# A change to a kernel

A Trainium2 kernel in raw Bass. Each change is traced through the code before it is run; then its result is given, and at the end why.

## The inputs

From the reference program:

~~~python
kernel_name = 'mk_adaln_d2_jaxref_r8_1da97c'
~~~

The reference program's inputs, by name, type and shape:

~~~text
L0_attn_x: float32 [8, 256, 128]
L0_attn_Wq: float32 [128, 128]
L0_attn_bq: float32 [128]
L0_attn_Wk: float32 [128, 128]
L0_attn_bk: float32 [128]
L0_attn_Wv: float32 [128, 128]
L0_attn_bv: float32 [128]
L0_attn_Wo: float32 [128, 128]
L0_attn_bo: float32 [128]
L0_ffn_router_w: float32 [16, 128]
L0_ffn_gate_up_proj: float32 [16, 128, 256]
L0_ffn_down_proj: float32 [16, 128, 128]
L0_ffn_shared_gate_w: float32 [512, 128]
L0_ffn_shared_up_w: float32 [512, 128]
L0_ffn_shared_down_w: float32 [128, 512]
L0_c: float32 [8, 128]
L0_wmod: float32 [128, 768]
L1_attn_W_Q: float32 [128, 128]
L1_attn_W_K: float32 [128, 128]
L1_attn_W_V: float32 [128, 128]
L1_attn_W_O: float32 [128, 128]
L1_ffn_w_gate: float32 [352, 128]
L1_ffn_w_up: float32 [352, 128]
L1_ffn_w_down: float32 [128, 352]
L1_c: float32 [8, 128]
L1_wmod: float32 [128, 768]
~~~

## The kernel

This version passes the check below. Parts that the changes do not touch are left out, as marked.

~~~python
from contextlib import ExitStack
import concourse.bass as bass
from concourse import mybir
ALU = mybir.AluOpType
ACT = mybir.ActivationFunctionType
AX_X = mybir.AxisListType.X
F32 = mybir.dt.float32
BF16 = mybir.dt.bfloat16
I32 = mybir.dt.int32
U32 = mybir.dt.uint32
ds = bass.ds
P = 128
NB, SEQ = 8, 256
TPB = SEQ // P
NT = NB * TPB
TOK = NB * SEQ
H, DH = 16, 8
HH = H // 2
# ... lines 19 to 22 left out
KNAT = 96
BLK = 32
NBLK = SEQ // BLK
# ... lines 26 to 29 left out
E, F = 16, 128
SF = 512
FT = SF // P
CAP = 32
SLOTS = CAP * P
W1 = 352
QB = 16
W1B = W1 // QB
ARENA = 25200
MAGIC = 1.5 * 2.0 ** 23
SA, CA, GA, SB, CB, GB = range(6)
def build(nc, x_in, ct_in, wmod_in, wattn0_in, bcol_in, brow_in, wattn1_in, router_in, wsh_in, wshd_in,
          wgu_in, wdn_in, ffn_up_in, ffn_down_in, out, stop=None, probe=None):
    with ExitStack() as ctx:
        def sb(name, shape, dt=F32):
            return ctx.enter_context(nc.sbuf_tensor(name, shape, dt))
        def sem(name):
            return ctx.enter_context(nc.semaphore(name))
# ... lines 48 to 50 left out
        bc = sb("bc", [P, NB, 4, P])
# ... lines 52 to 58 left out
        ident = sb("ident", [P, P])
# ... lines 60 to 68 left out
        w_gu = weights[:, 1552:1552 + 2 * E * F].rearrange("p (n f) -> p n f", n=E)
        w_dn = weights[:, 5648:5648 + E * F].rearrange("p (n e) -> p n e", n=E)
        zeros = sb("zeros", [P, 512])
        arena = sb("arena", [P, ARENA])
        class Region:
            def __init__(self):
                self.at = 0
            def take(self, n, dt=F32):
                words = n if dt in (F32, I32, U32) else (n + 1) // 2
                a = arena[:, self.at:self.at + words]
                self.at += words
                assert self.at <= ARENA, self.at
                return a if dt == F32 else a.bitcast(dt)
        ps = ctx.enter_context(nc.psum_tensor("ps", [P, 8, 512], F32))
# ... lines 83 to 88 left out
        slot_dram = nc.dram_tensor("slots", (SLOTS, P), F32).ap()
        y_dram = nc.dram_tensor("slot_results", (SLOTS, P), F32).ap()
# ... lines 91 to 114 left out
        shT = [r.take(512) for _ in range(FT)]
        sh_silu = [r.take(512) for _ in range(2)]
        et = lambda dt=F32: r.take(E * NT, dt).rearrange("p (e t) -> p e t", e=E)
        logit, is_top, tie, rank_in, total, upto, slot_of, picked = (et() for _ in range(8))
        onehot = et()
        onehotb = et(BF16)
        by_low = r.take(E)
        not_first = et()
        ones_e = r.take(E)
        tri = r.take(P, BF16)
        ones = r.take(P, BF16)
        top, low, score, pos = (r.take(NT) for _ in range(4))
        pos_i = r.take(NT, I32)
        part_tiles, tiles, end, start, start_slot = (r.take(E) for _ in range(5))
        tile_no = r.take(CAP * E).rearrange("p (i e) -> p i e", i=CAP)
        tile_no_i = r.take(CAP * E, I32).rearrange("p (i e) -> p i e", i=CAP)
# ... lines 131 to 137 stand in the diff
            return {**named, **{n + "0": start.get(n, 0) for n in named}}
        s_in = sems("in", "x ct wmod attn bias")
        s_id = sem("ident_made")
        s_half = sem("half_set")
        s_silu = sem("c_silu")
        mod = [sems(f"mod{i}", "spread col_mm col_read bc_mm bc_read done step") for i in range(2)]
        scb = h[:, 0:NB, :]
        ln = [sems("ln", "stat fold root xn xn_free bank_free")]
        for i, xn_end in ((1, NT), (2, 2 * NT + 1), (3, 3 * NT + 1)):
            ln.append(sems("ln", stat=NT * i, fold=7 * i, root=i, xn=xn_end, xn_free=(NB + 2) * ((i + 1) // 2),
                            bank_free=(NB + 2) * ((i + 1) // 2)))
        def act_mod_silu(act):
            act.wait_ge(s_in["ct"], 16)
            act.activation(sc[:], ct[:], ACT.Silu).then_inc(s_silu, 1)
        def dve_mod_spread(dve, L):
# ... lines 153 to 155 left out
            dve.tensor_copy(scb, sc[:, L, :].unsqueeze(2).to_broadcast([P, NB, P])).then_inc(m["spread"], 1)
        def pe_mod(pe, L):
# ... lines 158 to 160 left out
            for n, kind in enumerate((SA, CA)):
                mm = pe.matmul(ps_m[:, n * NB:(n + 1) * NB], wmod[:, L, kind, :], sc[:, L, :], start=True, stop=True)
            mm.then_inc(m["col_mm"], 1)
# ... lines 164 to 168 left out
        def act_mod(act, L):
            m = mod[L]
            if L:
                act.wait_ge(moe["added"], 3)
            act.wait_ge(m["col_mm"], 1)
            act.activation(modc[:, L, SA, :], ps_m[:, 0:NB], ACT.Copy).then_inc(m["col_read"], 1)
            act.activation(modc[:, L, CA, :], ps_m[:, NB:2 * NB], ACT.Copy, bias=1.0).then_inc(m["col_read"], 1)
# ... lines 176 to 191 left out
                dve.scalar_tensor_tensor(t1, g, -1.0, g, ALU.mult, ALU.max).then_inc(m["step"], 1)
                dve.tensor_scalar(t2, g, 0.0, 2.0, ALU.is_ge, ALU.mult).then_inc(m["step"], 1)
                dve.wait_ge(m["step"], n + 2)
                dve.tensor_scalar(t1, t1, 0.25, None, ALU.max).then_inc(m["step"], 1)
                dve.wait_ge(m["step"], n + 3)
                dve.scalar_tensor_tensor(g, t2, 1.0, t1, ALU.subtract, ALU.mult).then_inc(m["step"], 1)
# ... lines 198 to 242 left out
        def act_ln_modulate(act, s, L):
            act.wait_ge(mod[L]["col_read"], 2)
            act.sem_inc(s["bank_free"], 2)
            with act.Fori(0, NB // 2) as i:
                for p in range(2):
                    b = 2 * i + p
                    act.wait_ge(s["xn_free"], s["xn_free0"] + b + 3)
                    act.activation(hT[:, ds(b * SEQ, SEQ)], ps_nat[p][:, 0:SEQ], ACT.Identity,
                                   bias=modc[:, L, SA, ds(b, 1)],
                                   scale=modc[:, L, CA, ds(b, 1)]).then_inc(s["bank_free"], 1)
# ... lines 253 to 302 left out
        def pe_project_v(pe, s, L, src):
            for t in range(NT):
                if t % 4 == 0 and t >= 8:
                    pe.wait_ge(s["v_read"], s["v_read0"] + t // 4 - 1)
                mm = pe.matmul(ps_nat[t // 4 % 2][:, t % 4 * P:(t % 4 + 1) * P], src[:, t * P:(t + 1) * P],
# ... lines 308 to 320 left out
        class Att:
            def __init__(self, L):
                self.L = L
                self.slots = 8 if L == 0 else 4
                self.hs = self.slots // 2
                self.nat = 2 * self.slots
                self.keys = SEQ if L == 0 else P
                if L:
                    return
                self.s = sems("att", "qk_free qk_mm full_free part_free part0 part1 rest1 v_mm v_read "
                                  "nat_mm nat_read max_hi max_lo t_mm exp pv o_read misc_mm misc_read den "
                                  "y_added v_aug v_zero rows_zero consts")
                for n in ("stored", "stack", "rows"):
                    made["att"][n] = [[sem(f"att_{n}{i}{j}") for j in range(2)] for i in range(2)]
                self.s = sems("att", stored=(0, 0))
# ... lines 336 to 341 left out
            def plain(self, n):
                per = self.nat // 4
# ... lines 344 to 367 left out
        def pe_plain(pe, a, b, p, k, n):
# ... lines 369 to 376 left out
            for c, hd in enumerate(heads):
                k0 = 0 if a.L == 0 else qt * P
                mm = pe.matmul(ps_nat[n % 2][:, c * w:(c + 1) * w], stack_q[p][0:KNAT, hd, qt * P:(qt + 1) * P],
                               stack_k[p][0:KNAT, hd, k0:k0 + w], start=True, stop=True)
            mm.then_inc(s["nat_mm"], 1)
        def pe_scores(pe, a, b, p, k, u):
# ... lines 383 to 390 left out
            for c, (hd, kt, q0, nq) in enumerate(units):
                mm = pe.matmul(ps_t[u % 2][:, c * w:(c + 1) * w], stack_k[p][:, hd, kt * P:(kt + 1) * P],
                               stack_q[p][:, hd, q0:q0 + nq], start=True, stop=True)
            mm.then_inc(s["t_mm"], 1)
        def pe_values(pe, a, b, p, u):
# ... lines 396 to 403 left out
            for c, (hd, kt, q0, nq) in enumerate(units):
                jj, cc = divmod(hd - HH * hf, 4)
                mm = pe.matmul(ps_pv[32 * cc:32 * cc + 32, jj * SEQ + q0:jj * SEQ + q0 + nq],
# ... lines 407 to 409 left out
        def pe_max_T(pe, a, b, hf):
# ... lines 411 to 414 left out
            for qt in range(TPB):
                mm = pe.transpose(m_b[0:2 * HH, qt * P:(qt + 1) * P],
                                  mx_hl[hf][:, qt].rearrange("p a h -> p (a h)"), identb[:])
            mm.then_inc(s["misc_mm"], 1)
        def pe_o_T(pe, a, b, hf):
# ... lines 420 to 422 left out
            for qt in range(TPB):
                for jj in range(2):
                    mm = pe.transpose(ps_m[:, (2 * qt + jj) * P:(2 * qt + jj + 1) * P],
                                      o_sb[hf][:, jj * SEQ + qt * P:jj * SEQ + (qt + 1) * P], ident[:])
            mm.then_inc(s["misc_mm"], 1)
        def pe_on_T(pe, a, b):
            s = a.s
            pe.wait_ge(s["misc_read"], s["misc_read0"] + a.misc(b, "on"))
            for qt in range(TPB):
                mm = pe.transpose(ps_m[:, qt * P:(qt + 1) * P], o_nat[:, qt, :], ident[:])
            mm.then_inc(s["misc_mm"], 1)
        def pe_out(pe, a, b):
            s = a.s
            pe.wait_ge(s["misc_read"], s["misc_read0"] + a.misc(b, "wo"))
            for qt in range(TPB):
                mm = pe.matmul(ps_m[:, qt * P:(qt + 1) * P], oT[:, qt * P:(qt + 1) * P], wattn[a.L][:, 3, :],
# ... lines 439 to 482 left out
        def dve_max(dve, a, b, n):
            s = a.s
            hf, qt, heads = a.plain(n)
            per = a.nat // 4
# ... lines 487 to 692 left out
        def sp_iteration(sp, a, b, p, last=False, tail=False):
# ... lines 694 to 700 left out
        def sp_attention(sp, a):
            s = a.s
            for side in range(2):
                for turn in range(2):
                    sp.wait_ge(s["stored"][side][turn], s["stored0"][side] + (96, 160)[side])
            for b in range(2):
                for hf in range(2):
                    sp_stack(sp, a, b, b, hf)
            sp_rows(sp, a, 0, 0, 0)
            sp_iteration(sp, a, 0, 0)
            with sp.Fori(0, (NB - 4) // 2) as i:
                sp_iteration(sp, a, 2 * i + 1, 1)
                sp_iteration(sp, a, 2 * i + 2, 0)
            sp_iteration(sp, a, NB - 3, 1)
            sp_iteration(sp, a, NB - 2, 0, tail=True)
            sp_iteration(sp, a, NB - 1, 1, last=True, tail=True)
# ... lines 717 to 724 stand in the diff
                dve.tensor_scalar(h[:, ds(t, 1), :].rearrange("p a e -> p (a e)"),
                                  x[:, ds(t, 1), :].rearrange("p a e -> p (a e)"),
                                  lnt[:, 1, ds(t, 1)], lnt[:, 7, ds(t, 1)], ALU.subtract, ALU.mult).then_inc(s["xn"], 1)
            dve.wait_ge(s["xn"], s["xn0"] + NT)
            hb = h[:].rearrange("p (b t) e -> p b t e", b=NB)
            spread = lambda kind: bc[:, :, kind, :].unsqueeze(2).to_broadcast([P, NB, TPB, P])
            dve.tensor_tensor(hb, hb, spread(2), ALU.mult).then_inc(s["xn"], 1)
            dve.wait_ge(s["xn"], s["xn0"] + NT + 1)
            dve.tensor_tensor(hb, hb, spread(1), ALU.add).then_inc(ready, 1)
        def pe_h_transpose(pe):
            pe.wait_ge(moe["h_ready"], 1)
            for t in range(NT):
                if t % 4 == 0 and t >= 8:
                    pe.wait_ge(moe["hT"], t // 4 - 1)
                tr = pe.transpose(ps_nat[t // 4 % 2][:, t % 4 * P:(t % 4 + 1) * P], h[:, t, :], ident[:])
                if t % 4 == 3:
                    tr.then_inc(moe["hT_bank"], 1)
        def act_hT_out(act):
            for g in range(4):
                act.wait_ge(moe["hT_bank"], g + 1)
                act.activation(hT[:, g * 512:(g + 1) * 512], ps_nat[g % 2], ACT.Copy).then_inc(moe["hT"], 1)
        def pool_moe_constants(pool):
# ... lines 747 to 751 left out
            pool.iota(tile_no_i, pattern=[[1, CAP], [0, E]], base=0, channel_multiplier=0).then_inc(m["consts"], 1)
            pool.iota(expert[:, 0:E], pattern=[[-1, E]], base=E, channel_multiplier=0).then_inc(m["consts"], 1)
# ... lines 754 to 758 left out
            pool.tensor_copy(by_low, expert[:, 0:E]).then_inc(m["consts"], 1)
        MOE_CONSTS = 10
        def pe_router(pe):
            pe.wait_ge(moe["hT"], 4)
            pe.wait_ge(moe["weights"], 16 * 5)
            for t in range(NT):
                mm = pe.matmul(ps_nat[0][:, t * E:(t + 1) * E], hT[:, t * P:(t + 1) * P], w_router,
                               start=True, stop=True)
            mm.then_inc(moe["logit_mm"], 1)
        def dve_pick(dve):
            m, te = moe, lambda a: a.rearrange("p e t -> p t e")
            dve.wait_ge(m["logit_mm"], 1)
            dve.tensor_copy(te(logit), ps_nat[0][:, 0:NT * E].rearrange("p (t e) -> p t e", t=NT)).then_inc(m["router"], 1)
# ... lines 772 to 782 left out
            dve.tensor_tensor(onehot, weight, low.unsqueeze(1).to_broadcast([P, E, NT]), ALU.is_equal).then_inc(m["router"], 1)
            dve.wait_ge(m["router"], 6)
            dve.tensor_copy(onehotb, onehot).then_inc(m["onehot"], 1)
        def act_score(act):
            act.wait_ge(moe["router"], 2)
            act.activation(score, top, ACT.Sigmoid).then_inc(moe["score"], 1)
        def pe_count(pe):
            pe.wait_ge(moe["onehot"], 1)
            flat = onehotb.rearrange("p e t -> p (e t)")
            pe.matmul(ps_nat[1][:, 0:E * NT], tri, flat, start=True, stop=True)
            pe.matmul(ps_nat[1][:, 256:256 + E * NT], ones, flat, start=True, stop=True).then_inc(moe["count_mm"], 1)
        def dve_scale(dve):
            m = moe
            dve.wait_ge(m["score"], 1)
            dve.tensor_tensor(h_scaled, h[:], score.unsqueeze(2).to_broadcast([P, NT, P]), ALU.mult).then_inc(m["scaled"], 1)
        def dve_slots(dve):
            m = moe
            n = [6]
            def step(ins):
                n[0] += 1
                ins.then_inc(m["router"], 1)
                dve.wait_ge(m["router"], n[0])
# ... lines 805 to 811 left out
            step(dve.tensor_scalar(tiles, part_tiles, MAGIC, MAGIC, ALU.add, ALU.subtract))
            step(dve.tensor_tensor_scan(end, ones_e, tiles, 0.0, ALU.mult, ALU.add))
            step(dve.tensor_tensor(start, end, tiles, ALU.subtract))
            step(dve.tensor_scalar(start_slot, start, float(P), None, ALU.mult))
            step(dve.tensor_tensor(rank_in, v(ps_nat[1][:, 0:256]), upto, ALU.add))
            step(dve.tensor_tensor(rank_in, rank_in, total, ALU.subtract))
            step(dve.tensor_tensor(slot_of, rank_in, start_slot.unsqueeze(2).to_broadcast([P, E, NT]), ALU.add))
            step(dve.tensor_tensor(picked, slot_of, onehot, ALU.mult))
            step(dve.tensor_reduce(pos, picked.rearrange("p e t -> p t e"), AX_X, ALU.add))
            dve.tensor_copy(pos_i, pos).then_inc(m["pos"], 1)
            step(dve.tensor_tensor(past, end.unsqueeze(1).to_broadcast([P, CAP, E]), tile_no, ALU.is_le))
            step(dve.tensor_reduce(expert_f, past, AX_X, ALU.add))
            step(dve.tensor_scalar(expert_c, expert_f, E - 1.0, None, ALU.min))
            dve.tensor_copy(expert, expert_c).then_inc(m["expert"], 1)
        def pool_scatter(pool):
            m = moe
            pool.wait_ge(m["pos"], 1)
            pool.wait_ge(m["scaled"], 1)
            pool.wait_ge(m["zeroed"], 16 * 8)
            for t in range(NT):
                pool.indirect_dma_start(slot_dram, bass.IndirectOffsetOnAxis(ap=pos_i[:, t:t + 1], axis=0),
# ... lines 833 to 840 stand in the diff
        def dve_moe_add(dve):
            m = moe
            dve.wait_ge(m["sh_out"], 5)
            dve.wait_ge(m["gathered"], 16 * NT)
            n = 0
            g4 = gathered.rearrange("p (b t) e -> p b t e", b=NB)
            for out_, a, b_ in ((gathered, gathered, shared),
                                (g4, g4, bc[:, :, 3, :].unsqueeze(2).to_broadcast([P, NB, TPB, P])),
                                (x[:], x[:], gathered)):
                n += 1
                dve.tensor_tensor(out_, a, b_, ALU.mult if n == 2 else ALU.add).then_inc(m["added"], 1)
                dve.wait_ge(m["added"], n)
        def pe_shared(pe):
            m = moe
            pe.sem_inc(m["up_read"], 2)
            pe.sem_inc(m["down_mm"], 1)
            def down(c, f):
                pe.wait_ge(m["sh_act"], 4 * c + f + 1)
                if f == 0:
                    pe.wait_ge(m["sh_out"], c + 1)
                for k in range(4):
                    mm = pe.matmul(ps_pv[:, k * P:(k + 1) * P], shT[f][:, k * P:(k + 1) * P], w_shd[:, f, :],
                                   start=f == 0 and k == 0, stop=f == FT - 1, skip_group_check=True)
                mm.then_inc(m["down_mm"], 1)
            with pe.Fori(0, 4) as c:
                for f in range(FT):
                    pe.wait_ge(m["up_read"], 4 * c + f + 1)
                    for a in range(2):
                        mm = pe.matmul(ps_t[f % 2][:, a * 512:(a + 1) * 512], w_sh[:, a, f * P:(f + 1) * P],
                                       hT[:, ds(512 * c, 512)], start=True, stop=True)
                    mm.then_inc(m["up_mm"], 1)
                    if f:
                        down(c, f - 1)
                down(c, FT - 1)
        def act_shared(act):
            m = moe
            act.sem_inc(m["sh_out"], 1)
            with act.Fori(0, 4) as c:
                for f in range(FT):
                    act.wait_ge(m["up_mm"], 4 * c + f + 1)
                    act.activation(sh_silu[f % 2], ps_t[f % 2][:, 0:512], ACT.Silu).then_inc(m["sh_silu"], 1)
                act.wait_ge(m["down_mm"], 4 * c + 5)
                act.activation(shared[:, ds(4 * c, 4), :], ps_pv.rearrange("p (t e) -> p t e", t=4), ACT.Copy)                   .then_inc(m["sh_out"], 1)
        def dve_shared(dve):
            m = moe
            with dve.Fori(0, 4) as c:
                for f in range(FT):
                    dve.wait_ge(m["sh_silu"], 4 * c + f + 1)
                    dve.wait_ge(m["down_mm"], 4 * c + 1)
# ... lines 890 to 986 stand in the diff
        best8 = sb("best8", [NBLK, 8])
        best_at = sb("best_at", [NBLK, 8], U32)
        h_sel = h[:].rearrange("p t e -> p (t e)")
        def dve_block_sums(dve):
            dve.wait_ge(ln[2]["bank_free"], ln[2]["bank_free0"] + NB + 2)
            dve.tensor_reduce(sums, hT[:].rearrange("p (n k) -> p n k", k=BLK), AX_X, ALU.add).then_inc(sel["sum"], 1)
        def pe_block_qk(pe):
            pe.wait_ge(sel["sum"], 1)
            pe.wait_ge(mod[1]["col_read"], 2)
            for side in range(2):
                mm = pe.matmul(ps_m[:, side * 64:side * 64 + 64], wattn[1][:, side, :], sums, start=True, stop=True)
            mm.then_inc(sel["mm"], 1)
            pe.wait_ge(sel["read"], 1)
            for b in range(NB):
                mm = pe.matmul(ps_m[0:NBLK, 256:256 + NBLK], pooled[:, 0, b, :], pooled[:, 1, b, :],
                               start=b == 0, stop=b == NB - 1)
            mm.then_inc(sel["mm"], 1)
        def dve_select(dve):
            dve.wait_ge(sel["mm"], 1)
            dve.tensor_copy(pooled[:].rearrange("p a b n -> p (a b n)"), ps_m[:, 0:128]).then_inc(sel["read"], 1)
            dve.wait_ge(sel["mm"], 2)
            dve.tensor_copy(block_score[:], ps_m[0:NBLK, 256:256 + NBLK]).then_inc(sel["score"], 1)
            dve.wait_ge(sel["score"], 1)
            dve.max(best8[:], block_score[:]).then_inc(sel["score"], 1)
            dve.wait_ge(sel["score"], 2)
            dve.max_index(best_at[:], best8[:], block_score[:]).then_inc(sel["picked"], 1)
            dve.wait_ge(sel["picked"], 1)
            blocks = lambda a: a.rearrange("p (b i n) -> p b i n", b=NB, i=NBLK)
            for i in range(NBLK):
                best = dve.value_load(best_at[i:i + 1, 0:1], min_val=0, max_val=NBLK - 1)
# ... lines 1017 to 1023 stand in the diff
            o[0] += n
            return weights[:, o[0] - n:o[0]]
        wu_nat = wtake(6 * P).rearrange("p (t k) -> p t k", t=6)
        wd_nat = wtake(W1)
        wuT = wtake(2 * W1)
        wdT = wtake(3 * P).rearrange("p (f e) -> p f e", f=3)
# ... lines 1030 to 1044 stand in the diff
            n = src.shape[-1] // QB
            wide = lambda a: a.unsqueeze(2).to_broadcast([P, n, QB])
            k = n0
            def then(ins):
                nonlocal k
                ins.then_inc(step, 1)
                k = k + 1
                eng.wait_ge(step, k)
            then(eng.tensor_reduce(mx_, blk(src), AX_X, ALU.max, apply_absolute_value=True))
            then(eng.tensor_scalar(scale, mx_, 1.0 / 6.0, 1e-12, ALU.mult, ALU.max))
            then(eng.reciprocal(inv, scale))
            then(eng.scalar_tensor_tensor(blk(norm), blk(src), 1.0 - 2.0 ** -21, wide(inv), ALU.mult, ALU.mult))
            then(eng.tensor_scalar(magic.bitcast(I32), norm.bitcast(I32), 0x7F800000, None, ALU.bitwise_and))
            then(eng.tensor_scalar(magic, magic, 1.0, 1.5 * 2.0 ** 22, ALU.max, ALU.mult))
            then(eng.tensor_tensor(norm, norm, magic, ALU.add))
            then(eng.tensor_tensor(norm, norm, magic, ALU.subtract))
            if out_ is None:
                return None
            return eng.tensor_tensor(blk(out_), blk(norm), wide(scale), ALU.mult)
        def sp_ffn_weights(sp):
            sp.wait_ge(moe["y"], CAP)
            sp.dma_start(wu_nat[:, 0:5, :], ffn_up_in[0:5 * P, :].rearrange("(t p) k -> p t k", p=P)).then_inc(ffn["loaded"], 16)
            sp.dma_start(wu_nat[:, 5, :], ffn_up_in[2 * W1 - P:2 * W1, :]).then_inc(ffn["loaded"], 16)
            sp.dma_start(wd_nat, ffn_down_in).then_inc(ffn["loaded"], 16)
        def dve_ffn_weights(dve):
            f = ffn
            dve.wait_ge(moe["y"], CAP)
            dve.wait_ge(f["loaded"], 48)
            wu = wu_nat.rearrange("p t k -> p (t k)")
            fp4(dve, f["q_step"], 0, wu, wu, q_norm, q_magic, q_max, q_scale, q_inv).then_inc(f["wq"], 1)
            dve.wait_ge(f["wq"], 1)
            fp4(dve, f["q_step"], Q_STEPS, wd_nat, wd_nat, q_norm[:, 0:W1], q_magic[:, 0:W1], q_max[:, 0:W1B],
                q_scale[:, 0:W1B], q_inv[:, 0:W1B]).then_inc(f["wq"], 1)
        def pe_ffn_weights(pe):
            f = ffn
            pe.wait_ge(f["wq"], 2)
            pe.wait_ge(att[1].s["v_read"], att[1].s["v_read0"] + NT // 4)
            for t in range(6):
                mm = pe.transpose(ps_nat[t // 4][:, t % 4 * P:(t % 4 + 1) * P], wu_nat[:, t, :], ident[:])
            mm.then_inc(f["wT_mm"], 1)
            for t in range(3):
                w = min(P, W1 - t * P)
                mm = pe.transpose(ps_m[0:w, t * P:(t + 1) * P], wd_nat[:, t * P:t * P + w], ident[:])
            mm.then_inc(f["wT_mm"], 1)
        def act_ffn_weights(act):
            f = ffn
            act.wait_ge(f["wT_mm"], 1)
            act.activation(wuT[:, 0:512], ps_nat[0], ACT.Copy).then_inc(f["wT"], 1)
            act.activation(wuT[:, 512:576], ps_nat[1][:, 0:64], ACT.Copy).then_inc(f["wT"], 1)
            act.activation(wuT[:, 576:704], ps_nat[1][:, P:2 * P], ACT.Copy).then_inc(f["wT"], 1)
# ... lines 1095 to 1190 stand in the diff
        def _(sp):
            sp.dma_start(x[:], x_in.rearrange("(t p) e -> p t e", p=P)).then_inc(s_in["x"], 16)
            sp.dma_start(ct[:], ct_in).then_inc(s_in["ct"], 16)
            sp.dma_start(wmod[:], wmod_in).then_inc(s_in["wmod"], 16)
            sp.dma_start(wattn[0][:], wattn0_in).then_inc(s_in["attn"], 16)
            sp.dma_start(bcol[:], bcol_in).then_inc(s_in["bias"], 16)
            sp.dma_start(brow[:], brow_in.unsqueeze(0).to_broadcast([P, 2, P])).then_inc(s_in["bias"], 16)
            for dst, src in ((w_router, router_in), (w_sh, wsh_in), (w_shd, wshd_in), (w_gu, wgu_in), (w_dn, wdn_in)):
                sp.dma_start(dst, src).then_inc(moe["weights"], 16)
            sp.wait_ge(moe["zero"], 1)
            for q in range(8):
                sp.dma_start(slot_dram[q * 512:(q + 1) * 512, :].rearrange("(p a) e -> p (a e)", p=P), zeros[:])\
                    .then_inc(moe["zeroed"], 16)
# ... lines 1204 to 1214 left out
            if stop == "att1":
                sp.wait_ge(att[1].s["y_added"], att[1].s["y_added0"] + NB + 1)
                sp.dma_start(out.rearrange("(t p) e -> p t e", p=P), x[:]).then_inc(s_out, 16)
                sp.wait_ge(s_out, 16)
        @block.gpsimd
        def _(pool):
            pool.memset(half[:], -0.5).then_inc(s_half, 1)
            pool.memset(zeros[:], 0.0).then_inc(moe["zero"], 1)
            pool.memset(ident[:], 0.0).then_inc(s_id, 1)
# ... lines 1224 to 1231 left out
            pool.wait_ge(mod[0]["step"], 8)
            pool.wait_ge(s_in["bias"], 32)
            pool.wait_ge(ln[0]["xn"], NT)
            pool.tensor_tensor(h[:, 0:NB, :], bc[:, :, 0, :], brow[:, 1, :].unsqueeze(1).to_broadcast([P, NB, P]),
                               op=ALU.mult).then_inc(s_bo, 1)
# ... lines 1237 to 1254 left out
        def _(act):
# ... lines 1256 to 1272 left out
        def _(dve):
# ... lines 1274 to 1308 left out
        def _(pe):
# ... lines 1310 to 1359 left out
def kernel(**inputs):
# ... lines 1361 to 1369 left out
    result = run_bass_kernel_spmd(nc, [arrays], core_ids=[0])
    return result.results[0]["out"].reshape(NB, SEQ, P)
~~~

## The check

Each version is built for the chip and then run in the instruction-level simulator with its race detector on. The run must end, and the outputs must be finite and agree with the reference within bounds. A version can fail by a data race, a semaphore race, a deadlock, NaN or inf, wrong values, a read of memory that it has not written, or a refusal by the build. The simulator fills memory that was never written with NaN and refuses most reads of bytes that still belong to an earlier tile.

## Change 1, to the kernel above

~~~diff
--- before.py
+++ after.py
@@ -131,7 +131,8 @@
         past = r.take(CAP * E).rearrange("p (i e) -> p i e", i=CAP)
         expert_f, expert_c = r.take(CAP), r.take(CAP)
         expert = r.take(CAP, I32)
-        slot_in, slot_T, ex_silu, ex_act, ex_T, ex_y = ([r.take(P) for _ in range(2)] for _ in range(6))
+        slot_in, ex_y = ([r.take(P) for _ in range(4)] for _ in range(2))
+        slot_T, ex_silu, ex_act, ex_T = ([r.take(P) for _ in range(2)] for _ in range(4))
         made = {}
         def sems(prefix, names="", **start):
             named = made.setdefault(prefix, {n: sem(f"{prefix}_{n}") for n in names.split()})
@@ -717,8 +718,8 @@
         moe = sems("moe", "zero zeroed weights consts h_ready hT_bank hT logit_mm router onehot count_mm "
                    "pos expert score scaled scattered gathered up_mm up_read sh_silu sh_act down_mm sh_out "
                    "tA_mm slot_T gu_mm silu act tB_mm ex_T y_mm y added")
-        moe["slot_in"] = [sem(f"moe_slot_in{p}") for p in range(2)]
-        moe["y_stored"] = [sem(f"moe_y_stored{p}") for p in range(2)]
+        moe["slot_in"] = [sem(f"moe_slot_in{p}") for p in range(4)]
+        moe["y_stored"] = [sem(f"moe_y_stored{p}") for p in range(4)]
         def dve_ln_token_major(dve, s, ready):
             dve.wait_ge(s["root"], s["root0"] + 1)
             with dve.Fori(0, NT) as t:
@@ -833,8 +834,8 @@
                                         h_scaled[:, t, :], None).then_inc(m["scattered"], 16)
         def pool_gather(pool):
             m = moe
-            for p in range(2):
-                pool.wait_ge(m["y_stored"][p], 16 * CAP // 2)
+            for p in range(XBUF):
+                pool.wait_ge(m["y_stored"][p], 16 * CAP // XBUF)
             for t in range(NT):
                 pool.indirect_dma_start(gathered[:, t, :], None, y_dram,
                                         bass.IndirectOffsetOnAxis(ap=pos_i[:, t:t + 1], axis=0)).then_inc(m["gathered"], 16)
@@ -890,97 +891,114 @@
                     dve.tensor_tensor(shT[f], sh_silu[f % 2], ps_t[f % 2][:, 512:1024], ALU.mult).then_inc(m["sh_act"], 1)
                     dve.wait_ge(m["sh_act"], 4 * c + f + 1)
                     dve.sem_inc(m["up_read"], 1)
-        def staged(eng, stages, tiles=CAP):
-            depth = len(stages)
-            def step(i, p, k):
-                for d, stage in enumerate(stages):
-                    if stage is None or (isinstance(i, int) and not 0 <= i - d < tiles):
-                        continue
-                    stage(i - d, (p + d) % 2, k - (1 if d > p else 0) - (1 if d > p + 2 else 0))
-            for i in range(6):
-                step(i, i % 2, i // 2)
-            with eng.Fori(3, tiles // 2) as j:
-                step(2 * j, 0, j)
-                step(2 * j + 1, 1, j)
-            for i in range(tiles, tiles + depth - 1):
-                step(i, i % 2, i // 2)
-        def later(i):
-            return not isinstance(i, int) or i >= 2
+        class Item:
+            def __init__(self, j, unroll, at):
+                self.j, self.unroll, self.at = j, unroll, at
+                self.i = unroll * j + at
+            def buf(self, n):
+                return self.at % n
+            def turn(self, n):
+                return self.unroll // n * self.j + self.at // n
+            def reuses(self, n):
+                return not isinstance(self.i, int) or self.i >= n
+        def staged(eng, stages, items, unroll, head):
+            depth = max(d for d, _ in stages)
+            def step(j, c):
+                for d, stage in stages:
+                    item = Item(j, unroll, c - d)
+                    if not isinstance(item.i, int) or 0 <= item.i < items:
+                        stage(item)
+            for j in range(head):
+                for c in range(unroll):
+                    step(j, c)
+            with eng.Fori(head, items // unroll) as j:
+                for c in range(unroll):
+                    step(j, c)
+            for i in range(items, items + depth):
+                step(i // unroll, i % unroll)
         A_BANK = [ps[:, 0, 0:P], ps[:, 1, 0:P]]
         G_BANK = [ps[:, 2, 0:2 * F], ps[:, 3, 0:2 * F]]
         B_BANK = [ps[:, 4, 0:P], ps[:, 5, 0:P]]
         Y_BANK = [ps[:, 6, 0:P], ps[:, 7, 0:P]]
+        XBUF = 4
         def sp_experts(sp):
             m = moe
-            def load(i, p, k):
-                if later(i):
-                    sp.wait_ge(m["tA_mm"], i - 1)
-                sp.dma_start(slot_in[p], slot_dram[ds(i * P, P), :]).then_inc(m["slot_in"][p], 16)
-            def store(i, p, k):
-                sp.wait_ge(m["y"], i + 1)
-                sp.dma_start(y_dram[ds(i * P, P), :], ex_y[p]).then_inc(m["y_stored"][p], 16)
+            def load(t):
+                if t.reuses(XBUF):
+                    sp.wait_ge(m["tA_mm"], t.i - XBUF + 1)
+                sp.dma_start(slot_in[t.buf(XBUF)], slot_dram[ds(t.i * P, P), :]).then_inc(m["slot_in"][t.buf(XBUF)], 16)
+            def store(t):
+                sp.wait_ge(m["y"], t.i + 1)
+                sp.dma_start(y_dram[ds(t.i * P, P), :], ex_y[t.buf(XBUF)]).then_inc(m["y_stored"][t.buf(XBUF)], 16)
             sp.wait_ge(m["scattered"], 16 * NT)
-            staged(sp, [load, None, None, None, store])
+            staged(sp, [(0, load), (6, store)], CAP, 4, 3)
         def pe_experts(pe):
             m = moe
-            def expert_of(i):
-                return pe.value_load(expert[0:1, ds(i, 1)], min_val=0, max_val=E - 1)
-            def t_in(i, p, k):
-                pe.wait_ge(m["slot_in"][p], 16 * (k + 1))
-                if later(i):
-                    pe.wait_ge(m["slot_T"], i - 1)
-                pe.transpose(A_BANK[p], slot_in[p], ident[:]).then_inc(m["tA_mm"], 1)
-            def gate_up(i, p, k):
-                pe.wait_ge(m["slot_T"], i + 1)
-                if later(i):
-                    pe.wait_ge(m["act"], i - 1)
-                pe.matmul(G_BANK[p], slot_T[p], w_gu[:, ds(expert_of(i), 1), :].rearrange("p n f -> p (n f)"),
+            def expert_of(t):
+                return pe.value_load(expert[0:1, ds(t.i, 1)], min_val=0, max_val=E - 1)
+            def t_in(t):
+                p = t.buf(2)
+                pe.wait_ge(m["slot_in"][t.buf(XBUF)], 16 * (t.turn(XBUF) + 1))
+                if t.reuses(2):
+                    pe.wait_ge(m["slot_T"], t.i - 1)
+                pe.transpose(A_BANK[p], slot_in[t.buf(XBUF)], ident[:]).then_inc(m["tA_mm"], 1)
+            def gate_up(t):
+                p = t.buf(2)
+                e = expert_of(t)
+                pe.wait_ge(m["slot_T"], t.i + 1)
+                if t.reuses(2):
+                    pe.wait_ge(m["act"], t.i - 1)
+                pe.matmul(G_BANK[p], slot_T[p], w_gu[:, ds(e, 1), :].rearrange("p n f -> p (n f)"),
                           start=True, stop=True).then_inc(m["gu_mm"], 1)
-            def t_act(i, p, k):
-                pe.wait_ge(m["act"], i + 1)
-                if later(i):
-                    pe.wait_ge(m["ex_T"], i - 1)
+            def t_act(t):
+                p = t.buf(2)
+                pe.wait_ge(m["act"], t.i + 1)
+                if t.reuses(2):
+                    pe.wait_ge(m["ex_T"], t.i - 1)
                 pe.transpose(B_BANK[p], ex_act[p], ident[:]).then_inc(m["tB_mm"], 1)
-            def down(i, p, k):
-                pe.wait_ge(m["ex_T"], i + 1)
-                if later(i):
-                    pe.wait_ge(m["y"], i - 1)
-                pe.matmul(Y_BANK[p], ex_T[p], w_dn[:, ds(expert_of(i), 1), :].rearrange("p n f -> p (n f)"),
+            def down(t):
+                p = t.buf(2)
+                e = expert_of(t)
+                pe.wait_ge(m["ex_T"], t.i + 1)
+                if t.reuses(2):
+                    pe.wait_ge(m["y"], t.i - 1)
+                pe.matmul(Y_BANK[p], ex_T[p], w_dn[:, ds(e, 1), :].rearrange("p n f -> p (n f)"),
                           start=True, stop=True).then_inc(m["y_mm"], 1)
             pe.wait_ge(m["expert"], 1)
             pe.wait_ge(m["sh_out"], 5)
             pe.wait_ge(m["up_read"], 18)
-            staged(pe, [t_in, gate_up, t_act, down])
+            staged(pe, [(0, t_in), (1, gate_up), (3, t_act), (4, down)], CAP, 4, 3)
         def act_experts(act):
             m = moe
-            def silu(i, p, k):
-                act.wait_ge(m["gu_mm"], i + 1)
-                act.activation(ex_silu[p], G_BANK[p][:, 0:F], ACT.Silu).then_inc(m["silu"], 1)
-            def act_T(i, p, k):
-                act.wait_ge(m["tB_mm"], i + 1)
-                if later(i):
-                    act.wait_ge(m["y_mm"], i - 1)
-                act.activation(ex_T[p], B_BANK[p], ACT.Copy).then_inc(m["ex_T"], 1)
-            staged(act, [None, silu, act_T])
+            def silu(t):
+                act.wait_ge(m["gu_mm"], t.i + 1)
+                act.activation(ex_silu[t.buf(2)], G_BANK[t.buf(2)][:, 0:F], ACT.Silu).then_inc(m["silu"], 1)
+            def act_T(t):
+                act.wait_ge(m["tB_mm"], t.i + 1)
+                if t.reuses(2):
+                    act.wait_ge(m["y_mm"], t.i - 1)
+                act.activation(ex_T[t.buf(2)], B_BANK[t.buf(2)], ACT.Copy).then_inc(m["ex_T"], 1)
+            staged(act, [(1, silu), (3, act_T)], CAP, 4, 3)
         def dve_experts(dve):
             m = moe
-            def slot(i, p, k):
-                dve.wait_ge(m["tA_mm"], i + 1)
-                if later(i):
-                    dve.wait_ge(m["gu_mm"], i - 1)
-                dve.tensor_copy(slot_T[p], A_BANK[p]).then_inc(m["slot_T"], 1)
-            def gated(i, p, k):
-                dve.wait_ge(m["silu"], i + 1)
-                if later(i):
-                    dve.wait_ge(m["tB_mm"], i - 1)
+            def slot(t):
+                dve.wait_ge(m["tA_mm"], t.i + 1)
+                if t.reuses(2):
+                    dve.wait_ge(m["gu_mm"], t.i - 1)
+                dve.tensor_copy(slot_T[t.buf(2)], A_BANK[t.buf(2)]).then_inc(m["slot_T"], 1)
+            def gated(t):
+                p = t.buf(2)
+                dve.wait_ge(m["silu"], t.i + 1)
+                if t.reuses(2):
+                    dve.wait_ge(m["tB_mm"], t.i - 1)
                 dve.tensor_tensor(ex_act[p], ex_silu[p], G_BANK[p][:, F:2 * F], ALU.mult).then_inc(m["act"], 1)
-            def result(i, p, k):
-                dve.wait_ge(m["y_mm"], i + 1)
-                if later(i):
-                    dve.wait_ge(m["y_stored"][p], 16 * k)
-                dve.tensor_copy(ex_y[p], Y_BANK[p]).then_inc(m["y"], 1)
-            staged(dve, [slot, gated, None, result])
-        sel = sems("sel", "sum mm read score picked copied wfree")
+            def result(t):
+                dve.wait_ge(m["y_mm"], t.i + 1)
+                if t.reuses(XBUF):
+                    dve.wait_ge(m["y_stored"][t.buf(XBUF)], 16 * t.turn(XBUF))
+                dve.tensor_copy(ex_y[t.buf(XBUF)], Y_BANK[t.buf(2)]).then_inc(m["y"], 1)
+            staged(dve, [(0, slot), (2, gated), (5, result)], CAP, 4, 3)
+        sel = sems("sel", "sum mm read score picked copied")
         sums = stats[:].rearrange("p t s -> p (t s)")[:, 0:NB * NBLK]
         pooled = sb("pooled", [P, 2, NB, NBLK])
         block_score = sb("block_score", [NBLK, NBLK])
@@ -1017,7 +1035,7 @@
                 dve.tensor_copy(blocks(h_sel)[:, :, i, :],
                                 blocks(hT[:])[:, :, ds(best, 1), :].rearrange("p b i n -> p b (i n)"))\
                    .then_inc(sel["copied"], 1)
-        ffn = sems("ffn", "loaded q_step wq wT_mm wT h_ready hn hq tA_mm xT gu_mm silu act aq tB_mm aT down y added")
+        ffn = sems("ffn", "loaded h_norm a_norm q_step wq wT_mm wT h_ready aq_step hq tA_mm xT gu_mm silu act aq tB_mm aT down y added")
         s_out = sem("out_stored")
         o = [0]
         def wtake(n):
@@ -1030,15 +1048,13 @@
         q_norm, q_magic = wtake(6 * P), wtake(6 * P)
         q_max, q_scale, q_inv = (wtake(6 * P // QB) for _ in range(3))
         r = Region()
-        hn = r.take(TOK)
-        hm = r.take(TOK)
-        h_max, h_scale, h_inv = (r.take(TOK // QB) for _ in range(3))
-        hq = [r.take(P) for _ in range(2)]
-        xT = [r.take(P) for _ in range(2)]
-        f_silu, f_act, f_q, f_norm, f_magic = ([r.take(W1) for _ in range(2)] for _ in range(5))
-        f_max, f_scale, f_inv = ([r.take(W1B) for _ in range(2)] for _ in range(3))
-        aT = [r.take(3 * P).rearrange("p (f t) -> p f t", f=3) for _ in range(2)]
-        f_y = [r.take(P) for _ in range(2)]
+        PW, PP = 2 * W1, 2 * P
+        h_norm, h_magic, hq, xT = ([r.take(PP) for _ in range(2)] for _ in range(4))
+        h_max, h_scale, h_inv = ([r.take(PP // QB) for _ in range(2)] for _ in range(3))
+        f_silu, f_act, f_q, f_norm, f_magic = ([r.take(PW) for _ in range(2)] for _ in range(5))
+        f_max, f_scale, f_inv = ([r.take(PW // QB) for _ in range(2)] for _ in range(3))
+        aT = [r.take(6 * P).rearrange("p (t f n) -> p t f n", t=2, f=3) for _ in range(2)]
+        f_y = [r.take(PP) for _ in range(2)]
         Q_STEPS = 8
         def fp4(eng, step, n0, src, out_, norm, magic, mx_, scale, inv):
             blk = lambda a: a.rearrange("p (n k) -> p n k", k=QB)
@@ -1095,96 +1111,126 @@
             act.wait_ge(f["wT_mm"], 2)
             act.activation(wdT[:, 0:2, :], ps_m[:, 0:2 * P].rearrange("p (f e) -> p f e", f=2), ACT.Copy).then_inc(f["wT"], 1)
             act.activation(wdT[0:W1 - 2 * P, 2, :], ps_m[0:W1 - 2 * P, 2 * P:3 * P], ACT.Copy).then_inc(f["wT"], 1)
-        FA = [ps[:, 0, 0:P], ps[:, 1, 0:P]]
-        FG = [ps[:, 2, 0:W1], ps[:, 3, 0:W1]]
-        FU = [ps[:, 4, 0:W1], ps[:, 5, 0:W1]]
-        FB, FY = ps[:, 6, :], ps[:, 7, 0:P]
+        NPAIR = NT // 2
+        FA, FY = ps[:, 0, 0:PP], ps[:, 1, 0:PP]
+        FGU = ps[:, 2:6, :].rearrange("p (t a) n -> p t a n", t=2)
+        FB = ps[:, 6:8, :]
+        def pairs(a):
+            return a.rearrange("p (t n) -> p t n", t=2)
         def pe_ffn(pe):
             f = ffn
-            def t_in(i, p, k):
-                pe.wait_ge(f["hq"], i + 1)
-                if later(i):
-                    pe.wait_ge(f["xT"], i - 1)
-                pe.transpose(FA[p], hq[p], ident[:]).then_inc(f["tA_mm"], 1)
-            def gate_up(i, p, k):
-                pe.wait_ge(f["xT"], i + 1)
-                if later(i):
-                    pe.wait_ge(f["act"], i - 1)
-                pe.matmul(FG[p], xT[p], wuT[:, 0:W1], start=True, stop=True)
-                pe.matmul(FU[p], xT[p], wuT[:, W1:2 * W1], start=True, stop=True).then_inc(f["gu_mm"], 1)
-            def t_act(i, p, k):
-                pe.wait_ge(f["aq"], i + 1)
-                pe.wait_ge(f["aT"], 2 * i)
-                for c in range(3):
-                    w = min(P, W1 - c * P)
-                    mm = pe.transpose(FB[0:w, c * P:(c + 1) * P], f_q[p][:, c * P:c * P + w], ident[:])
+            def t_in(t):
+                p = t.buf(2)
+                pe.wait_ge(f["hq"], t.i + 1)
+                pe.wait_ge(f["xT"], t.i)
+                for n in range(2):
+                    mm = pe.transpose(FA[:, n * P:(n + 1) * P], hq[p][:, n * P:(n + 1) * P], ident[:])
+                mm.then_inc(f["tA_mm"], 1)
+            def gate_up(t):
+                p = t.buf(2)
+                pe.wait_ge(f["xT"], t.i + 1)
+                pe.wait_ge(f["act"], t.i)
+                for n in range(2):
+                    for a in range(2):
+                        mm = pe.matmul(FGU[:, n, a, 0:W1], xT[p][:, n * P:(n + 1) * P], wuT[:, a * W1:(a + 1) * W1],
+                                       start=True, stop=True)
+                mm.then_inc(f["gu_mm"], 1)
+            def t_act(t):
+                pe.wait_ge(f["aq"], t.i + 1)
+                pe.wait_ge(f["aT"], 2 * t.i)
+                for n in range(2):
+                    for c in range(3):
+                        w = min(P, W1 - c * P)
+                        mm = pe.transpose(FB[0:w, n, c * P:(c + 1) * P],
+                                          f_q[t.buf(2)][:, n * W1 + c * P:n * W1 + c * P + w], ident[:])
                 mm.then_inc(f["tB_mm"], 1)
-            def down(i, p, k):
-                pe.wait_ge(f["aT"], 2 * i + 2)
-                pe.wait_ge(f["y"], i)
-                for c in range(3):
-                    w = min(P, W1 - c * P)
-                    mm = pe.matmul(FY, aT[p][0:w, c, :], wdT[0:w, c, :], start=c == 0, stop=c == 2)
+            def down(t):
+                pe.wait_ge(f["aT"], 2 * t.i + 2)
+                pe.wait_ge(f["y"], t.i)
+                for n in range(2):
+                    for c in range(3):
+                        w = min(P, W1 - c * P)
+                        mm = pe.matmul(FY[:, n * P:(n + 1) * P], aT[t.buf(2)][0:w, n, c, :], wdT[0:w, c, :],
+                                       start=c == 0, stop=c == 2)
                 mm.then_inc(f["down"], 1)
             pe.wait_ge(f["wT"], 5)
-            staged(pe, [t_in, gate_up, t_act, down], NT)
+            staged(pe, [(1, t_in), (2, t_act), (1, gate_up), (2, down)], NPAIR, 2, 2)
         def act_ffn(act):
             f = ffn
-            def x_T(i, p, k):
-                act.wait_ge(f["tA_mm"], i + 1)
-                if later(i):
-                    act.wait_ge(f["gu_mm"], i - 1)
-                act.activation(xT[p], FA[p], ACT.Copy).then_inc(f["xT"], 1)
-            def silu(i, p, k):
-                act.wait_ge(f["gu_mm"], i + 1)
-                if later(i):
-                    act.wait_ge(f["act"], i - 1)
-                act.activation(f_silu[p], FG[p], ACT.Silu).then_inc(f["silu"], 1)
-            def a_T(i, p, k):
-                act.wait_ge(f["tB_mm"], i + 1)
-                if later(i):
-                    act.wait_ge(f["down"], i - 1)
-                act.activation(aT[p][:, 0:2, :], FB[:, 0:2 * P].rearrange("p (f t) -> p f t", f=2), ACT.Copy).then_inc(f["aT"], 1)
-                act.activation(aT[p][0:W1 - 2 * P, 2, :], FB[0:W1 - 2 * P, 2 * P:3 * P], ACT.Copy).then_inc(f["aT"], 1)
-            staged(act, [x_T, silu, a_T], NT)
+            def x_T(t):
+                act.wait_ge(f["tA_mm"], t.i + 1)
+                if t.reuses(2):
+                    act.wait_ge(f["gu_mm"], t.i - 1)
+                act.activation(xT[t.buf(2)], FA, ACT.Copy).then_inc(f["xT"], 1)
+            def silu(t):
+                act.wait_ge(f["gu_mm"], t.i + 1)
+                if t.reuses(2):
+                    act.wait_ge(f["act"], t.i - 1)
+                act.activation(pairs(f_silu[t.buf(2)]), FGU[:, :, 0, 0:W1], ACT.Silu).then_inc(f["silu"], 1)
+            def a_T(t):
+                act.wait_ge(f["tB_mm"], t.i + 1)
+                if t.reuses(2):
+                    act.wait_ge(f["down"], t.i - 1)
+                act.activation(aT[t.buf(2)][:, :, 0:2, :], FB[:, :, 0:2 * P].rearrange("p t (f n) -> p t f n", f=2),
+                               ACT.Copy).then_inc(f["aT"], 1)
+                rest_ = W1 - 2 * P
+                act.activation(aT[t.buf(2)][0:rest_, :, 2, :], FB[0:rest_, :, 2 * P:3 * P], ACT.Copy).then_inc(f["aT"], 1)
+            staged(act, [(1, x_T), (2, a_T), (1, silu)], NPAIR, 2, 2)
         def dve_ffn(dve):
             f = ffn
             dve.wait_ge(f["h_ready"], 1)
-            fp4(dve, f["q_step"], 2 * Q_STEPS, h[:].rearrange("p t e -> p (t e)"), None, hn, hm, h_max, h_scale, h_inv)
-            def q_out(i, p, k):
-                if later(i):
-                    dve.wait_ge(f["tA_mm"], i - 1)
-                per = P // QB
-                dve.tensor_tensor(hq[p].rearrange("p (n k) -> p n k", k=QB),
-                                  hn[:, ds(i * P, P)].rearrange("p (n k) -> p n k", k=QB),
-                                  h_scale[:, ds(i * per, per)].unsqueeze(2).to_broadcast([P, per, QB]),
-                                  ALU.mult).then_inc(f["hq"], 1)
-            def act_q(i, p, k):
-                dve.wait_ge(f["silu"], i + 1)
-                dve.tensor_tensor(f_act[p], f_silu[p], FU[p], ALU.mult).then_inc(f["act"], 1)
-                dve.wait_ge(f["act"], i + 1)
-                if later(i):
-                    dve.wait_ge(f["tB_mm"], i - 1)
-                fp4(dve, f["q_step"], 3 * Q_STEPS + Q_STEPS * i, f_act[p], f_q[p], f_norm[p], f_magic[p], f_max[p],
-                    f_scale[p], f_inv[p]).then_inc(f["aq"], 1)
-            def gated(i, p, k):
-                dve.wait_ge(f["down"], i + 1)
-                if later(i):
-                    dve.wait_ge(f["added"], i - 1)
-                dve.tensor_tensor(f_y[p], FY, bc[:, ds(k, 1), 3, :].rearrange("p a e -> p (a e)"), ALU.mult).then_inc(f["y"], 1)
-            staged(dve, [q_out, act_q, None, gated], NT)
+            def h_q(t):
+                p = t.buf(2)
+                if t.reuses(2):
+                    dve.wait_ge(f["hq"], t.i - 1)
+                fp4(dve, f["q_step"], 2 * Q_STEPS + Q_STEPS * t.i, h[:].rearrange("p t e -> p (t e)")[:, ds(t.i * PP, PP)],
+                    None, h_norm[p], h_magic[p], h_max[p], h_scale[p], h_inv[p])
+                dve.sem_inc(f["h_norm"], 1)
+            def act_q(t):
+                p = t.buf(2)
+                dve.wait_ge(f["silu"], t.i + 1)
+                dve.tensor_tensor(pairs(f_act[p]), pairs(f_silu[p]), FGU[:, :, 1, 0:W1], ALU.mult).then_inc(f["act"], 1)
+                dve.wait_ge(f["act"], t.i + 1)
+                if t.reuses(2):
+                    dve.wait_ge(f["aq"], t.i - 1)
+                fp4(dve, f["aq_step"], Q_STEPS * t.i, f_act[p], None, f_norm[p], f_magic[p], f_max[p],
+                    f_scale[p], f_inv[p])
+                dve.sem_inc(f["a_norm"], 1)
+            def gated(t):
+                dve.wait_ge(f["down"], t.i + 1)
+                if t.reuses(2):
+                    dve.wait_ge(f["added"], t.i - 1)
+                dve.tensor_tensor(pairs(f_y[t.buf(2)]), pairs(FY), bc[:, ds(t.i, 1), 3, :].to_broadcast([P, 2, P]),
+                                  ALU.mult).then_inc(f["y"], 1)
+            staged(dve, [(0, h_q), (1, act_q), (2, gated)], NPAIR, 2, 2)
         def pool_ffn(pool):
             f = ffn
-            def add(i, p, k):
-                pool.wait_ge(f["y"], i + 1)
-                xt = x[:, ds(i, 1), :].rearrange("p a e -> p (a e)")
-                pool.tensor_tensor(xt, xt, f_y[p], op=ALU.add).then_inc(f["added"], 1)
-            staged(pool, [add], NT)
+            def scaled(out_, norm, scale):
+                blk = lambda a: a.rearrange("p (n k) -> p n k", k=QB)
+                n = norm.shape[-1] // QB
+                return pool.tensor_tensor(blk(out_), blk(norm), scale.unsqueeze(2).to_broadcast([P, n, QB]), op=ALU.mult)
+            def h_out(t):
+                p = t.buf(2)
+                pool.wait_ge(f["h_norm"], t.i + 1)
+                if t.reuses(2):
+                    pool.wait_ge(f["tA_mm"], t.i - 1)
+                scaled(hq[p], h_norm[p], h_scale[p]).then_inc(f["hq"], 1)
+            def a_out(t):
+                p = t.buf(2)
+                pool.wait_ge(f["a_norm"], t.i + 1)
+                if t.reuses(2):
+                    pool.wait_ge(f["tB_mm"], t.i - 1)
+                scaled(f_q[p], f_norm[p], f_scale[p]).then_inc(f["aq"], 1)
+            def add(t):
+                pool.wait_ge(f["y"], t.i + 1)
+                xt = x[:, ds(2 * t.i, 2), :]
+                pool.tensor_tensor(xt, xt, pairs(f_y[t.buf(2)]), op=ALU.add).then_inc(f["added"], 1)
+            staged(pool, [(0, h_out), (1, a_out), (2, add)], NPAIR, 2, 2)
         def sp_out(sp):
-            with sp.Fori(0, NT) as t:
+            with sp.Fori(0, NPAIR) as t:
                 sp.wait_ge(ffn["added"], t + 1)
-                sp.dma_start(out[ds(t * P, P), :], x[:, ds(t, 1), :].rearrange("p a e -> p (a e)")).then_inc(s_out, 16)
-            sp.wait_ge(s_out, 16 * NT)
+                sp.dma_start(out[ds(t * PP, PP), :].rearrange("(t p) e -> p t e", p=P), x[:, ds(2 * t, 2), :]).then_inc(s_out, 16)
+            sp.wait_ge(s_out, 16 * NPAIR)
         s_bo = sem("out_bias")
         block = ctx.enter_context(nc.Block())
         @block.sync
~~~

### Trace

1. The hunks in order.
- Arena: `slot_in, ex_y` go from 2 to 4 buffers of 128 words. The other four expert buffers keep 2.
- Semaphores: `moe["slot_in"]` and `moe["y_stored"]` have 4 each.
- `pool_gather`: 4 waits of `16 * CAP // XBUF` = 128.
- `staged`/`Item`: explicit stage offsets, an unroll and a head count. `later` goes.
- Expert stages: SP 0/6, PE 0/1/3/4, ACT 1/3, DVE 0/2/5. PSUM banks 0-7 as before.
- `sel` loses `wfree`. `ffn` loses `hn` and gains `h_norm`, `a_norm`, `aq_step`.
- FFN region: pair-sized buffers.
- FFN: pairs of tiles, FA bank 0, FY bank 1, FGU banks 2-5, FB banks 6-7. Pool now does the scale multiplies.
- `sp_out`: 8 stores of 256 rows.

2. Space. Four more 128-word buffers add 512 words at the end of the MoE region. The earlier `take` lines are partly left out, so that total cannot be formed. FFN: 8·256 + 6·16 + 10·704 + 6·44 + 2·768 + 2·256 = 11,496 of 25,200 words.

3. `staged` for the experts: 32 items, unroll 4, head 3. Head steps are 0..11, the loop is j = 3..7 (steps 12..31), and the epilogue is `range(32, 32 + depth)`. For SP depth is 6, so step 37 is `step(9, 1)`: store at = -5, i = 36-5 = 31. That is the last item. At j = 3, c = 0, store has at = -6, i = 6, buf = -6 % 4 = 2 = 6 % 4, turn = 3 + (-6)//4 = 1 = 6//4. Floor arithmetic holds. A symbolic item always counts as reusing; the least loop item is 6, at least 4, so that is right.

4. Four-deep buffers. `load` i waits `tA_mm >= i - 3`, meaning transpose i-4 has finished: load 4 waits 1, load 31 waits 28. `t_in` waits `16 * (turn + 1)`: item 0 waits 16, item 31 waits 128 on buffer 3. Can two loads on one semaphore overlap? Load i+4 follows transpose i, which waited for load i's full 16, so no. `result` i waits `16 * (i // 4)` before rewriting `ex_y`; result 4 waits 16 on buffer 0. Store i+4 follows `y` of i+4, so `y_stored` is likewise never fed by two DMAs in flight. Since each semaphore belongs to one slot, the Trainium skill's DMA page is satisfied: only the full 16 means all data has landed, one semaphore per in-flight slot.

5. Do two-deep expert buffers still have their guards? `slot_T` on `gu_mm >= i-1`, `ex_act` on `tB_mm >= i-1`, `ex_T` on `y_mm >= i-1`, A on `slot_T >= i-1`, G on `act >= i-1`, B on `ex_T >= i-1`, Y on `y >= i-1`. `ex_silu` has no wait of its own, but `silu` i waits gate_up i, which waited `act >= i-1`, hence gated i-2 read it.

6. Could the new offsets cycle? At PE step s: `t_in(s)` needs slot(s-2); `gate_up(s-1)` needs slot(s-1) and gated(s-3), both in DVE step s-1. There gated(s-3) needs silu(s-3), which needs PE step s-2. `t_act(s-3)` needs gated(s-3) and act_T(s-5). `down(s-4)` needs act_T(s-4), ACT step s-1, needing t_act(s-4) from PE step s-1; and result(s-6), DVE step s-1, needing down(s-6) from PE step s-2 and store(s-10), SP step s-4. SP's load(s-4) there needs transpose s-8. Every edge points backwards.

7. `expert_of` now precedes the stage waits. It reads `expert`, guarded once by `pe.wait_ge(m["expert"], 1)`. The number of unrolled `value_load` calls roughly doubles (about 16 to 32); how the builder recycles registers is not shown, so this stays a small build risk.

8. FFN `staged`: 8 items, unroll 2, head 2, loop j = 2..3, epilogue steps 8 and 9. Least loop item: 4-2 = 2, at least 2. Last `down`, `gated` and `add`: step 9, i = 7.

9. `h_q`: `fp4(..., None, ...)` has eight `then` calls, each followed by `eng.wait_ge(step, k)`. Base 16 + 8i: item 0 ends at 24, item 7 at 80. `act_q` interleaves, which would break a shared count, but it uses `aq_step` from 8i. Does `dve.sem_inc(f["h_norm"], 1)` fire before the subtract lands? The last `eng.wait_ge(step, k)` precedes it, so norm and scale are complete. The same holds for `a_norm`.

10. Pool handoff. `h_out` waits `h_norm >= i+1` and `tA_mm >= i-1`; DVE reuses `h_norm[p]` and `h_scale[p]` after `hq >= i-1`. `a_out` waits `a_norm >= i+1` and `tB_mm >= i-1`; DVE reuses `f_norm[p]` after `aq >= i-1`. All operands are SBUF, which matters because the Trainium skill's PSUM page bars GpSimd from PSUM. Widths: 256/16 = 16 and 704/16 = 44, matching the scale tiles.

11. Single PSUM buffers. FA: `t_in` waits `xT >= i`. FGU: `act >= i`, and act i-1 follows silu i-1. FB: `aT >= 2 * t.i`, with two increments per item. FY: `y >= i`. No engine reads a bank while PE writes it.
- FY holds two groups in bank 1: n = 0 runs c = 0,1,2 to its end before n = 1 starts. The clear covers only bits, and the first group is finished.
- Gate/up outputs lie in banks 2+2n+a, 352 columns each, under 512.
- FB row tail: w = 96 is written, and `FB[0:rest_, ...]` reads 96.
- DVE takes one PSUM input in `act_q` and in `gated`.

12. SBUF guards on the FFN: `xT` by `gu_mm >= i-1`, `f_silu` by `act >= i-1`, `aT` by `down >= i-1`, `f_y` by `added >= i-1`. `f_act` belongs to DVE, whose steps are all waited.

13. FFN cycle question. PE step s: t_in(s-1), t_act(s-2), gate_up(s-1), down(s-2). t_act(s-2) needs a_out(s-2), Pool step s-1, from act_q(s-2), DVE step s-1, from silu(s-2) and gate_up(s-2), PE step s-1. gate_up(s-1) needs x_T(s-1), which opens ACT step s, and act_q(s-2). down(s-2) needs a_T(s-2), after t_act(s-2) of the same PE step, and gated(s-3). Pool's h_out(s-1) stands behind add(s-4)'s step s-2 at most, fed by down(s-4). No cycle.

14. Values. Pair i is batch i since TPB = 2, so `bc[:, ds(t.i, 1), 3, :]` broadcast over two tiles is right. The fp4 blocks of 16 do not straddle 128 or 352 (22 blocks). `out[ds(t * PP, PP), :]` split `(t p)` matches x tiles 2t, 2t+1; the wait is 16·8.

15. Weighing: no ordering, count or shape fault follows. The riskiest new access is Pool reading `h_norm`/`f_norm` after a bare `sem_inc`, closed by `eng.wait_ge(step, k)` inside `fp4` and by the `hq`/`aq` waits on reuse. What is left is builder limits on registers and lines not shown. The forecast is a pass.

Verdict before the run: it passes the check (chance of passing: 82 in 100).

### Result

The version passed the check.

## Why change 1 passed

A near version deadlocked:

~~~text
DeadlockException: Deadlock detected!
simulate(): machine quiescent with 18 timeline(s) still parked — deadlock:
  core 0 I-1298: parked on SemWait { wait: SyncWait { sync_type: semaphore, id: 214, ant_name: Some("ffn_h_norm"), wait_mode: sem_ge_imm, wait_value: Some(2), wait_reg: None }, receive_overhead_ns: 35 }
  core 0 I-2171: parked on SemWait { wait: SyncWait { sync_type: semaphore, id: 223, ant_name: Some("ffn_tA_mm"), wait_mode: sem_ge_imm, wait_value: Some(2), wait_reg: None }, receive_overhead_ns: 8 }
[cut]
~~~

From that version to this one:

~~~diff
--- before.py
+++ after.py
@@ -999,5 +999,5 @@
                 dve.tensor_copy(ex_y[t.buf(XBUF)], Y_BANK[t.buf(2)]).then_inc(m["y"], 1)
             staged(dve, [(0, slot), (2, gated), (5, result)], CAP, 4, 3)
-        sel = sems("sel", "sum mm read score picked copied wfree")
+        sel = sems("sel", "sum mm read score picked copied")
         sums = stats[:].rearrange("p t s -> p (t s)")[:, 0:NB * NBLK]
         pooled = sb("pooled", [P, 2, NB, NBLK])
@@ -1036,5 +1036,5 @@
                                 blocks(hT[:])[:, :, ds(best, 1), :].rearrange("p b i n -> p b (i n)"))\
                    .then_inc(sel["copied"], 1)
-        ffn = sems("ffn", "loaded h_norm a_norm q_step wq wT_mm wT h_ready hn hq tA_mm xT gu_mm silu act aq tB_mm aT down y added")
+        ffn = sems("ffn", "loaded h_norm a_norm q_step wq wT_mm wT h_ready aq_step hq tA_mm xT gu_mm silu act aq tB_mm aT down y added")
         s_out = sem("out_stored")
         o = [0]
@@ -1184,5 +1184,5 @@
                 if t.reuses(2):
                     dve.wait_ge(f["hq"], t.i - 1)
-                fp4(dve, f["q_step"], 2 * Q_STEPS + 2 * Q_STEPS * t.i, h[:].rearrange("p t e -> p (t e)")[:, ds(t.i * PP, PP)],
+                fp4(dve, f["q_step"], 2 * Q_STEPS + Q_STEPS * t.i, h[:].rearrange("p t e -> p (t e)")[:, ds(t.i * PP, PP)],
                     None, h_norm[p], h_magic[p], h_max[p], h_scale[p], h_inv[p])
                 dve.sem_inc(f["h_norm"], 1)
@@ -1194,5 +1194,5 @@
                 if t.reuses(2):
                     dve.wait_ge(f["aq"], t.i - 1)
-                fp4(dve, f["q_step"], 3 * Q_STEPS + 2 * Q_STEPS * t.i, f_act[p], None, f_norm[p], f_magic[p], f_max[p],
+                fp4(dve, f["aq_step"], Q_STEPS * t.i, f_act[p], None, f_norm[p], f_magic[p], f_max[p],
                     f_scale[p], f_inv[p])
                 dve.sem_inc(f["a_norm"], 1)
~~~

The easiest place to break is the fp4 step counting on DVE. Each `then` adds one and waits for an absolute value `k`, so the base `n0` must equal the count already reached in DVE's issue order.

The weight calls leave `q_step` at 16. The line `2 * Q_STEPS + Q_STEPS * t.i` gives `h_q` bases 16, 24, … with end values 24 to 80. `act_q` counts apart on `aq_step`, from 0.

The near version put both on `q_step`, with bases 16 + 16i and 24 + 16i, as if the order were `h_q(0)`, `act_q(0)`, `h_q(1)`. But `staged(dve, [(0, h_q), (1, act_q), (2, gated)]` runs `h_q(1)` before `act_q(0)`. After `h_q(0)` the count is 24; the first `then` of `h_q(1)` raises it to 25 and waits for 33. DVE alone can raise it, so it stops with `h_norm` at 1.

I-1298, waiting for `ffn_h_norm` >= 2, is likely Pool's `h_out(1)`. I-2171, waiting for `ffn_tA_mm` >= 2, is likely ACT's `x_T(1)`, behind the transpose that `h_out(1)` would feed. DVE's own wait is not in the printed part. The deciding rule comes from the code.

On a chip. No chip run of this version is shown, and a pass in the simulator leaves that open.

The trace in hindsight. The forecast was right. Step 9 decided it: it counted 24 after item 0 and 80 after item 7, and noted that `act_q` interleaves and has `aq_step` of its own. That is the near version's fault, though the last step named the Pool handoff as the riskiest access and did not rank the counting. Step 2 left the MoE arena total open because lines are left out, and step 7 left the register use of the `value_load` calls (16 to 32, recounted) open; the pass settles both for this build.

To carry over. When a software-pipelined loop calls a helper that waits for absolute semaphore counts, work out each call's base in the engine's real issue order, in which a later item's early stage runs before an earlier item's late stage. Where two stages interleave, check whether they share one counter.
